# A change to a kernel

A Trainium2 kernel in raw Bass. Each change is traced through the code before it is run; then its result is given, and at the end why.

## The inputs

From the reference program:

~~~python
kernel_name = 'mk_lm_tower_d1_tok_ids768_r4_b79e98'
~~~

The reference program's inputs, by name, type and shape:

~~~text
x: int32 [2, 1024]
L0_tok_link_ids: int32 [8]
L0_tok_wte: float32 [50257, 192]
L0_tok_gamma: float32 [192]
L0_tok_beta: float32 [192]
L0_tok_W_proj: float32 [512, 192]
L0_tok_W_val: float32 [512, 192]
L0_tok_W_out: float32 [192, 512]
L0_tok_value_traces: float32 [8, 64, 64]
L0_attn_W_qkv: float32 [192, 576]
L0_attn_b_qkv: float32 [576]
L0_attn_W_proj: float32 [192, 192]
L0_attn_b_proj: float32 [192]
L0_attn_W_gp: float32 [192, 49]
L0_attn_alpha: float32 []
L0_ffn_phi: float32 [64, 16, 192]
L0_ffn_ln_g: float32 [64, 192]
L0_ffn_ln_b: float32 [64, 192]
L0_ffn_w1: float32 [64, 192, 384]
L0_ffn_b1: float32 [64, 384]
L0_ffn_w2: float32 [64, 384, 192]
L0_ffn_b2: float32 [64, 192]
~~~

## The kernel

This version passes the check below. Parts that the changes do not touch are left out, as marked.

~~~python
from contextlib import ExitStack
import concourse.bass as bass
from concourse import mybir
F32 = mybir.dt.float32
F32R = mybir.dt.float32r
I32 = mybir.dt.int32
ALU = mybir.AluOpType
ACT = mybir.ActivationFunctionType
AX = mybir.AxisListType.X
P = 128
def build(nc, a, out):
    NB, S = a["x"].shape
    D = a["L0_tok_wte"].shape[1]
# ... lines 14 to 19 left out
    DB = D - P
    Q = 64
    KT = S // P
    NT = NB * KT
# ... lines 24 to 29 left out
    NS = NE * NP
    ST = NS // P
    PAIRS = ST // 2
# ... lines 33 to 38 left out
    SCALE = float(D) ** -0.5
# ... lines 40 to 42 left out
    def sb(name, shape, dt=F32, where=None, side="left"):
        return (where or ctx).enter_context(nc.sbuf_tensor(name, shape, dt, side=side))
    def sem(name):
        return ctx.enter_context(nc.semaphore(name))
    with ctx:
        ident = sb("ident", [P, P])
# ... lines 49 to 57 left out
        mhalf = sb("mhalf", [P, 32])
# ... lines 59 to 64 left out
        rsC = sb("rsC", [P, NT])
        riC = sb("riC", [P, NT])
        nmC = sb("nmC", [P, NT])
        mxC = sb("mxC", [P, NT])
        zero = sb("zero", [P, 1])
        csq = sb("csq", [P, NB, ST])
# ... lines 71 to 76 stand in the diff
            X1L.append(sb(f"X1L{b}", [P, 2, S], F32R, where))
        def queries(b, where):
            for names, tile in ((qAh, "qAh"), (qAl, "qAl"), (qB, "qB"), (gD, "gD"), (gL, "gL"), (gP, "gP")):
                names.append(sb(f"{tile}{b}", [P, S], F32R, where))
        attn0, front0, tops = ExitStack(), ExitStack(), ExitStack()
        keys(0, attn0)
        XH = sb("XH", [P, 2, NB * SLOTS * Q], F32R, front0)
# ... lines 84 to 90 left out
        top = sb("top", [P, NS], where=tops)
        ctop = sb("ctop", [P, NS], where=tops)
# ... lines 93 to 96 left out
        XL = sb("XL", [P, 2, NB * SLOTS * Q], F32R, front1)
# ... lines 98 to 104 left out
        xs = sb("xs", [P, ST, 2 * P])
# ... lines 106 to 108 left out
        xsT = sb("xsT", [P, 2, NE, NB, NP])
# ... lines 110 to 125 left out
        idx = sb("idx", [P, NB * (KT + 1)], I32, front)
# ... lines 127 to 135 left out
        tok = sb("tok", [P, NB * (KT + 1), D], where=front)
# ... lines 137 to 169 left out
        uP = sb("uP", [P, NB, D], F32R, late)
# ... lines 171 to 197 left out
        AREA = 2 * S + S + KT * P + NB * D + KT * NS + 3 * NS + KT * XN + 8 * P
# ... lines 199 to 205 left out
        ys = sb("ys", [P, YR, NB, D])
        used = PB * P + 2 * HID + 2 * HC * P + YB * D + YR * NB * D
# ... lines 208 to 215 left out
        def bank(k, n=1):
            return ps[:, k:k + n, :].rearrange("p k c -> p (k c)")
        names = """ids_side ids_moved in_ids in_tok in_mix in_attn in_phi barrier v_chain a_chain p_chain x1l_zeroed   idx_ready
              mask_ready   cnt_ready wpt_ready setup_filled setup_taken
            ones_ready half_ready front_stats front_rstd xh_ready xT_filled xh_copied xl_ready q_filled q_squared
            q_normed q_fac qe_ready gram_done cprime_done cc_ready xm_ready update_done r1_ready traces_done
            tt_ready mix_done mm_ready xl_ones wn_ready h_filled h_stats h_rstd h_taken x1_ready x1T_filled
            x1h_ready x1l_ready pr_filled pr_taken g_gelu g_shifted g_exp gw_ready gwT_filled gwT_hi gwT_taken
            u_filled u_taken qp_filled qph_taken qpl_taken alpha_exp s_filled gw_filled s_copied z_ready e_ready
# ... lines 225 to 231 stand in the diff
        ys_stored = [sem(f"ys_stored{i}") for i in range(YB)]
        ys_loaded = [sem(f"ys_loaded{i}") for i in range(YR)]
        w1_loaded = [sem(f"w1_loaded{r}") for r in range(RING)]
        w2_loaded = [sem(f"w2_loaded{r}") for r in range(RING)]
        def loaded(g):
# ... lines 237 to 243 left out
        INNER = KT - 3
        PER_PASS = 2
        FIRST_PASS = KT + 1
        ON_POOL = [(0, 2), (0, 3), (0, 6), (0, 7), (1, 6), (1, 7)]
        ON_DVE = [(b, k) for b in range(NB) for k in range(KT) if (b, k) not in ON_POOL]
        def logit_bank(i):
            return 2 * (i % 2) if i < KT else 0
        def x2T_bank(i):
# ... lines 252 to 257 stand in the diff
            return lsr[:, k % 4 if b else k, :]
        def ls_free(eng, b, k):
            if b:
                eng.wait_ge(m["dispatched"], k + 1)
        def shifted(eng, b, k):
            if (b, k) in ON_POOL:
                eng.wait_ge(m["d_shifted"], ON_POOL.index((b, k)) + 1)
            else:
                eng.wait_ge(m["d_shifted_v"], ON_DVE.index((b, k)) + 1)
        def half_of(blk):
            b, hf = divmod(blk, S // 512)
            return b, slice(hf * 512, (hf + 1) * 512)
        def x2(i):
            return x2a[:, i, :] if i < KT else x2b[:, i - KT, :]
        def pass_tiles(s):
            if FIRST_PASS <= s < FIRST_PASS + KT // PER_PASS:
                return [PER_PASS * (s - FIRST_PASS) + k for k in range(PER_PASS)]
# ... lines 275 to 286 left out
        def store_half(eng, jj):
            o4 = out.rearrange("b (q k j) d -> b q j k d", k=KT, j=2)
            for i in range(0, NT, 4):
                b, k = divmod(i, KT)
                eng.wait_ge(m["yp_taken"], NT * (ST - 1) + i + 4)
                eng.dma_start(o4[b, :, jj, k:k + 4, :], res[jj * Q:(jj + 1) * Q, i:i + 4, :]).then_inc(m["stored"], 16)
        @block.sync
        def _(sp):
# ... lines 295 to 298 left out
            sp.dma_start(ident[:], a["c_ident"]).then_inc(m["in_ids"], 16)
            sp.dma_start(links[:], a["L0_tok_link_ids"].unsqueeze(0).broadcast_to([P, NL])).then_inc(m["in_tok"], 16)
            sp.dma_start(valid[:], a["c_valid"]).then_inc(m["in_tok"], 16)
            sp.dma_start(gam[:], a["L0_tok_gamma"].unsqueeze(0).broadcast_to([P, D])).then_inc(m["in_tok"], 16)
            sp.dma_start(bet[:], a["L0_tok_beta"].unsqueeze(0).broadcast_to([P, D])).then_inc(m["in_tok"], 16)
# ... lines 304 to 312 left out
            sp.dma_start(bproj[:], a["L0_attn_b_proj"].unsqueeze(0).broadcast_to([P, D])).then_inc(m["in_attn"], 16)
            sp.dma_start(aw[:, 0:1], a["L0_attn_alpha"].broadcast_to([P, 1])).then_inc(m["in_attn"], 16)
# ... lines 315 to 335 left out
            sp.wait_ge(m["pair_done"], PAIRS)
# ... lines 337 to 342 left out
            for g in range(NG - RING):
                sp.wait_ge(m["hid_filled"], g + 1)
# ... lines 345 to 350 left out
        def _(pool):
            pc = [0]
            def link(ins):
                pc[0] += 1
                ins.then_inc(m["p_chain"], 1)
                pool.wait_ge(m["p_chain"], pc[0])
            nc.gpsimd.memset(ones[:], 1.0).then_inc(m["ones_ready"], 1)
            link(nc.gpsimd.memset(mhalf[:], -0.5))
            nc.gpsimd.memset(XL[DB:P, 1, :].bitcast(F32), 1.0).then_inc(m["xl_ones"], 1)
            pool.wait_ge(m["idx_ready"], 1)
            def front_factors(b):
                t = slice(b * KT, (b + 1) * KT)
                pool.wait_ge(m["front_stats"], (b + 1) * KT)
                link(nc.gpsimd.tensor_scalar(ve[:, t], mv[:, t, 1], 1e-5, None, ALU.add))
                link(nc.gpsimd.tensor_tensor(rstd[:, t], ve[:, t], mhalf[:, 0:KT], ALU.pow))
                link(nc.gpsimd.tensor_tensor(nmr[:, t], mv[:, t, 0], rstd[:, t], ALU.mult))
                nc.gpsimd.tensor_scalar(nmr[:, t], nmr[:, t], -1.0, None, ALU.mult).then_inc(m["front_rstd"], 1)
            for i in range(NB * (KT + 1)):
# ... lines 369 to 371 left out
                nc.gpsimd.indirect_dma_start(
                    tok[:, i, :], None, a["L0_tok_wte"], bass.IndirectOffsetOnAxis(ap=idx[:, i:i + 1], axis=0)
                ).then_inc(gathered[i], 16)
            front_factors(1)
            pool.wait_ge(m["front_rstd"], NB)
            for b in range(NB):
                nc.gpsimd.memset(X1L[b][DB:P, 1, :].bitcast(F32), 1.0).then_inc(m["xl_ones"], 1)
            pool.wait_ge(m["xl_ones"], 1 + NB)
            def rsqrt(i, eps):
                link(nc.gpsimd.tensor_scalar(ve[:, i:i + 1], mv[:, i, 1:2], eps, None, ALU.add))
                return nc.gpsimd.tensor_tensor(rstd[:, i:i + 1], ve[:, i:i + 1], mhalf[:, 0:1], ALU.pow)
            def head_factors(i):
                pool.wait_ge(m["q_normed"], i + 1)
                link(nc.gpsimd.tensor_scalar(fac[:, i, :], ss[:, i, :], 1e-16, None, ALU.max))
                link(nc.gpsimd.tensor_tensor(fac[:, i, :], fac[:, i, :], mhalf[:, 0:HEADS], ALU.pow))
                nc.gpsimd.tensor_scalar(fac[:, i, :], fac[:, i, :], mask[:, i:i + 1], None, ALU.mult).then_inc(m["q_fac"], 1)
# ... lines 388 to 390 left out
            def ln_factors(i, eps, done):
                link(rsqrt(i, eps))
                nc.gpsimd.tensor_scalar(nmr[:, i:i + 1], mv[:, i, 0:1], rstd[:, i:i + 1], -1.0,
                                        ALU.mult, ALU.mult).then_inc(done, 1)
# ... lines 395 to 400 left out
            for b in range(NB):
                nc.gpsimd.memset(X1L[b][DB:P, 1, :].bitcast(F32), 0.0).then_inc(m["x1l_zeroed"], 1)
            pool.wait_ge(m["x1l_zeroed"], NB)
            link(nc.gpsimd.memset(x2a[:, :, 0:1], 1.0))
            nc.gpsimd.memset(X2L[DB:P, :, 1, :].bitcast(F32), 0.0).then_inc(m["ones_written"], 1)
            pool.wait_ge(m["ones_written"], 1)
            pool.wait_ge(m["ph_summed"], 1)
            link(nc.gpsimd.tensor_scalar(prs[:], pss[:], 1e-6, None, ALU.add))
            nc.gpsimd.tensor_tensor(prs[:].rearrange("p c k -> p (c k)"), prs[:].rearrange("p c k -> p (c k)"),
                                    mhalf[:, 0:2 * NP], ALU.pow).then_inc(m["ph_rsqrt"], 1)
# ... lines 411 to 434 stand in the diff
                        if n < 4:
# ... lines 436 to 442 stand in the diff
                shift(*x)
            for j in range(PAIRS):
                xs_factors(1, j)
            meet(pool, 2)
            def choose(g):
                if g >= PB:
                    pool.wait_ge(m["y_filled"], g - PB + 1)
                nc.gpsimd.tensor_copy(pick[:, g % PB, :].rearrange("p (e r) -> p e r", e=GE),
                                      sel[:, GE * g:GE * (g + 1)].bitcast(F32).unsqueeze(2).broadcast_to([P, GE, NB * NP])
# ... lines 452 to 454 left out
            for g in range(NG):
# ... lines 456 to 461 left out
                rows = slice((g % 2) * GE * NP, (g % 2 + 1) * GE * NP)
                y4 = ys_dram[g].rearrange("(j b s) d -> b j s d", b=NB, s=NP)
                for b in range(NB):
                    nc.gpsimd.dma_start(ys[rows, t % YR, b, :], y4[b]).then_inc(ys_loaded[t % YR], 16)
        @block.tensor
        def _(pe):
# ... lines 468 to 477 left out
            def permute(dst, src, n):
                for b in range(NB):
                    for jj in range(2):
                        last = mm(dst[jj * Q:(jj + 1) * Q, b * n:(b + 1) * n], ident[:, b * Q:(b + 1) * Q],
# ... lines 482 to 498 left out
            for name, lo, n in (("wpA", 0, P), ("wpB1", CB1, P), ("wpB2", CB2, DB + 2)):
                d = fill(name)
                for t in range(HP):
                    last = nc.tensor.transpose(d[0:n, t * P:(t + 1) * P], wpt[:, t, lo:lo + n], ident[:])
                filled(last)
            def prepare(name):
                if name in ("wqT", "wkT", "wvT3"):
# ... lines 506 to 508 left out
                    for c, (lo, n) in enumerate(((0, P), (P, DB))):
                        cols = slice(y * D + lo, y * D + lo + n)
                        nc.tensor.transpose(d[0:n, c * D:c * D + P], wqkA[:, cols], ident[:])
                        last = nc.tensor.transpose(d[0:n, c * D + P:(c + 1) * D], wqkB[:, cols], ident[0:DB, 0:DB])
# ... lines 513 to 523 left out
                elif name in ("tvA", "tvB"):
# ... lines 525 to 527 left out
                    for t in range(HP):
                        last = nc.tensor.transpose(d[0:n, t * P:(t + 1) * P], wv[:, t, lo:lo + n], ident[:])
                elif name in ("toA", "toB"):
                    n, rows = {"toA": (P, woA), "toB": (DB, woB)}[name]
                    d = fill(name)
                    for t in range(HP):
                        last = nc.tensor.transpose(d[:, t * n:(t + 1) * n], rows[:, t * P:(t + 1) * P], ident[0:n, 0:n])
# ... lines 535 to 541 left out
            def slots(b, s):
                lo = (b * SLOTS + s) * Q
                return slice(lo, lo + P)
            gram = bank(4)[:, 0:HP * DT].rearrange("p (t c) -> p t c", t=HP)
            cpr = bank(5)
            def tok_T(i):
# ... lines 548 to 551 left out
                nc.tensor.transpose(d[:, 0:P], xh[:, i % 3, 0:P], ident[:])
                nc.tensor.transpose(d[:, P:2 * P], xh[:, i % 3, P:P + 2 * DB], ident[:]).then_inc(m["xT_filled"], 1)
# ... lines 554 to 621 left out
            pe.wait_ge(m["wn_ready"], NB)
# ... lines 623 to 630 left out
            def x1_T(i):
# ... lines 632 to 636 left out
                nc.tensor.transpose(d[:, P:2 * P], x1t[:, i % 3, P:P + 2 * DB], ident[:]).then_inc(m["x1T_filled"], 1)
# ... lines 638 to 645 left out
            pe.wait_ge(m["xl_ones"], 1 + NB)
# ... lines 647 to 655 left out
            for blk in range(NT * P // 512):
                for c0, w in ((0, slice(0, P)), (1, slice(P, P + 2 * DB))):
# ... lines 658 to 668 left out
            for j in range(NT // 4):
                for q in range(4):
                    last = nc.tensor.transpose(bank(j)[:, q * P:(q + 1) * P], gw[:, 4 * j + q, :], ident[:])
                last.then_inc(m["gwT_filled"], 1)
            def phi_T(j):
# ... lines 674 to 677 left out
                for q in range(8):
                    last = nc.tensor.transpose(d[:, q * NE:(q + 1) * NE], phn[:, 8 * p8 + q, half * P:(half + 1) * P],
                                               ident[0:NE, 0:NE])
                last.then_inc(m["ph_filled"], 1)
            def beside_scores():
                for j in range(4):
                    phi_T(j)
                for b in range(NB):
# ... lines 686 to 693 left out
            pe.wait_ge(m["x1l_zeroed"], NB)
            def scores(i, held):
                b, k = divmod(i, KT)
                n = slice(k * P, (k + 1) * P)
                if i >= 1:
                    pe.wait_ge(m["s_copied"], i)
                if held:
                    pe.wait_ge(m["l_copied"], held[0] + 1)
                for hf in range(2):
                    d = bank(hf)
                    c = slice(hf * 512, (hf + 1) * 512)
# ... lines 705 to 712 left out
                if held:
                    pe.wait_ge(m["l_copied"], held[1] + 1)
                for hf in range(2):
                    d = bank(2 + hf)
                    c = slice(hf * 512, (hf + 1) * 512)
# ... lines 718 to 720 left out
            def turn(i):
# ... lines 722 to 725 left out
                else:
                    pe.wait_ge(m["ph_copied"], 4)
                    pe.wait_ge(m["u_taken"], NB)
                if i >= KT:
                    pe.wait_ge(m["x2l_ready"], min(KT, PER_PASS * (i - KT + 1)))
                for k in range(KT):
                    last = nc.tensor.transpose(bank(4 + k // 4)[:, (k % 4) * P:(k % 4 + 1) * P],
                                               zz[:, i % 2, k * P:(k + 1) * P], ident[:])
                    if k % 4 == 3:
                        last.then_inc(m["et_filled"], 1)
            def attend(i):
                b, k = divmod(i, KT)
                n = slice(k * P, (k + 1) * P)
# ... lines 739 to 750 left out
            def x2_T(i):
                pe.wait_ge(m["x2_ready"], i + 1)
                if 2 <= i < KT or i >= KT + 2:
                    pe.wait_ge(m["x2l_ready"], i - 1)
# ... lines 755 to 757 left out
                nc.tensor.transpose(d[:, 0:P], x2(i)[:, 1:1 + P], ident[:])
                nc.tensor.transpose(d[:, P:2 * P], x2(i)[:, 1 + P:1 + P + 2 * DB], ident[:]).then_inc(m["x2T_filled"], 1)
            def logits(i):
                pe.wait_ge(m["x2l_ready"], i + 1)
                if i == 0:
                    pe.wait_ge(m["ph_ready"], 1)
                if i < KT:
                    s = FIRST_PASS + i // PER_PASS
                    pe.wait_ge(m["z_ready"] if i % 2 else m["s_copied"], s + 1)
                elif i > KT:
                    pe.wait_ge(m["l_copied"], i)
                for hf in range(2):
                    d = bank(logit_bank(i) + hf)
                    c = slice(hf * 512, (hf + 1) * 512)
# ... lines 772 to 775 left out
                    mm(d, xHt[:, 1, :], phB[:, c], start=False, stop=False)
                    last = mm(d, xLt[:, 1, :], phB[:, c], start=False, stop=True)
                last.then_inc(m["l_filled"], 1)
            def dispatch(b, k, pairs):
                i = b * KT + k
# ... lines 781 to 787 stand in the diff
                for j in pairs:
                    for t in (2 * j, 2 * j + 1):
                        d = acc_bank(b, j)[:, (t % 2) * 256:(t % 2) * 256 + 1 + D]
# ... lines 791 to 796 stand in the diff
                    pe.wait_ge(m["xsT_ready"], j + 1)
                for half in range(2):
                    for t in (2 * j, 2 * j + 1):
                        last = nc.tensor.transpose(bank(4 + j)[:, half * 256 + (t % 2) * P:half * 256 + (t % 2 + 1) * P],
                                                   xs[:, t, half * P:(half + 1) * P], ident[:])
                last.then_inc(m["xsT_filled"], 1)
            for s in range(NT + 1):
# ... lines 804 to 814 left out
                if s == FIRST_PASS - 1:
# ... lines 816 to 822 left out
            for i in range(KT, NT):
# ... lines 824 to 826 left out
                k, half = divmod(i - KT, 2)
                last = dispatch(0, k, (2 * half, 2 * half + 1))
                if half:
                    last.then_inc(m["dispatched"], 1)
            for j in range(PAIRS):
# ... lines 832 to 841 stand in the diff
                    last = dispatch(1, k, (j,))
                last.then_inc(m["pair_done"], 1)
                if j >= 2:
                    xs_T(1, j - 2)
            xs_T(1, PAIRS - 2)
            xs_T(1, PAIRS - 1)
            meet(pe, 2)
            def hidden_bias(g):
                if g >= 1:
                    pe.wait_ge(m["hid_gelu"], g)
                pe.wait_ge(m["pick_ready"], g + 1)
                mm(bank(0)[:, 0:HID], pick[:, g % PB, :], bhl[:, 0:HID], start=True, stop=False, skip_group_check=True)
            def hidden(g):
# ... lines 855 to 862 left out
                last.then_inc(m["hid_filled"], 1)
            def hidden_T(g):
                pe.wait_ge(m["hid_gelu"], g + 1)
                if g >= 1:
                    pe.wait_ge(m["hT_ready"], g)
                for c in range(HC):
                    last = nc.tensor.transpose(bank(1)[:, c * P:(c + 1) * P], hs[:, g % 2, c:HID:HC], ident[:])
                last.then_inc(m["hT_filled"], 1)
# ... lines 871 to 874 left out
            def expert_out(g):
                r = g % RING
                pe.wait_ge(w2_loaded[r], loaded(g))
                pe.wait_ge(m["hT_ready"], g + 1)
# ... lines 879 to 883 left out
                last.then_inc(m["y_filled"], 1)
            def combine_T(u):
                t, b = divmod(u, NB)
                if u >= 1:
                    pe.wait_ge(m["cT_copied"], u)
                for k in range(KT):
                    last = nc.tensor.transpose(bank(3 + k // 4)[:, (k % 4) * P:(k % 4 + 1) * P],
                                               ec(b * KT + k)[:, t * P:(t + 1) * P], ident[:])
                last.then_inc(m["cT_filled"], 1)
            def combine(u):
                t, b = divmod(u, NB)
                pe.wait_ge(m["cT_copied"], u + 1)
                pe.wait_ge(ys_loaded[t % YR], 16 * 2 * NB * (t // YR + 1))
# ... lines 897 to 921 left out
        def _(act):
            sc = nc.scalar
            ac = [0]
            def link(ins):
                ac[0] += 1
                ins.then_inc(m["a_chain"], 1)
                act.wait_ge(m["a_chain"], ac[0])
            def normalise(i):
# ... lines 930 to 936 left out
                sc.activation(xh[:, i % 3, 0:D], tok[:, t, :], ACT.Identity, bias=nmr[:, i:i + 1], scale=rstd[:, i:i + 1])
                sc.activation(xh[:, i % 3, D:D + DB], tok[:, t, P:D], ACT.Identity, bias=nmr[:, i:i + 1],
                              scale=rstd[:, i:i + 1]).then_inc(m["xh_ready"], 1)
            def masked(i):
# ... lines 941 to 944 left out
                sc.activation(xm[:, i % 3, 0:D], xh[:, i % 3, 0:D], ACT.Copy, scale=mask[:, i:i + 1])
                sc.copy(xm[:, i % 3, D:D + 1], mask[:, i:i + 1]).then_inc(m["xm_ready"], 1)
            def hi_parts(i):
# ... lines 948 to 950 left out
                sc.copy(XH[:, :, lo:lo + P], bank(i % 2)[:, 0:2 * P].rearrange("p (h c) -> p h c", h=2)
                        ).then_inc(m["xh_copied"], 1)
            def squares(i):
# ... lines 954 to 956 left out
                sc.activation(sq[:, i % 2, :], q_bank(i), ACT.Square).then_inc(m["q_squared"], 1)
# ... lines 958 to 966 left out
            for t in range(0, HP, 2):
                last = sc.copy(mm_[:, t, :], bank(t // 2)[:, 0:D])
            last.then_inc(m["mm_ready"], 1)
            for s in range(NT + 6):
                if 4 <= s < NT + 4:
                    i = s - 4
                    act.wait_ge(m["x1T_filled"], i + 1)
                    sc.copy(X1H[i // KT][:, :, (i % KT) * P:(i % KT + 1) * P], bank(3 + i % 2)[:, 0:2 * P].rearrange("p (h c) -> p h c", h=2)
                            ).then_inc(m["x1h_ready"], 1)
                if 2 <= s < NT + 2:
# ... lines 977 to 981 left out
                    sc.activation(x1t[:, i % 3, 0:D], d[:, 0:D], ACT.Identity, bias=nmr[:, i:i + 1], scale=rstd[:, i:i + 1])
                    sc.activation(x1t[:, i % 3, D:D + DB], d[:, P:D], ACT.Identity, bias=nmr[:, i:i + 1],
                                  scale=rstd[:, i:i + 1]).then_inc(m["x1_ready"], 1)
                if s >= 6:
                    i = s - 6
                    act.wait_ge(m["pr_filled"], i + 1)
                    sc.copy(pr[:, i, :], bank(5 + i % 2)[:, 0:W2N]).then_inc(m["pr_taken"], 1)
            meet(act, 1)
            logit = pr[:, :, D:D + G]
            sc.activation(logit, logit, ACT.Gelu).then_inc(m["g_gelu"], 1)
            for j in range(2 * (NT * P // 512)):
# ... lines 993 to 995 left out
                sc.copy((qB if c0 else qAh)[b][:, n], bank(4 + j % 4)).then_inc(m["qph_taken"], 1)
                if j == 1:
                    act.wait_ge(m["g_shifted"], 1)
                    sc.activation(logit, logit, ACT.Exp).then_inc(m["g_exp"], 1)
                    sc.activation(aw[:, 1:2], aw[:, 0:1], ACT.Exp, scale=-1.0).then_inc(m["alpha_exp"], 1)
            for j in range(NT // 4):
                act.wait_ge(m["gwT_filled"], j + 1)
                b, c = half_of(j)
                sc.copy(gP[b][0:DB, c], bank(j)[0:DB, :])
                sc.copy(gD[b][:, c], bank(j)).then_inc(m["gwT_hi"], 1)
            def phi_parts(s):
                if s == 0:
                    for j in range(4):
                        half, p8 = divmod(j, 2)
                        act.wait_ge(m["ph_filled"], j + 1)
                        sc.copy(phT[:, half, :].rearrange("d (n p) -> d p n", p=NP)[:, 8 * p8:8 * p8 + 8, :],
                                bank(4 + j % 2).rearrange("d (p n) -> d p n", n=NE)).then_inc(m["ph_copied"], 1)
                if s == 1:
                    act.wait_ge(m["ph_copied"], 4)
                    act.wait_ge(m["u_filled"], NB)
                    sc.activation(phsq, phT[:], ACT.Square).then_inc(m["ph_squared"], 1)
                if s == 6:
                    act.wait_ge(m["ph_scaled"], 1)
                    sc.copy(phAh[:], phT[:, 0, :])
                    sc.copy(phB[:], phT[:, 1, :]).then_inc(m["ph_hi"], 1)
            def biased_scores(i):
# ... lines 1022 to 1024 left out
                sc.activation(scs[:], bank(0, 2), ACT.Identity, bias=pr[:, i, W2N - 1:W2N]).then_inc(m["s_copied"], 1)
            def exps(i):
                act.wait_ge(m["norm_ready"], i + 1)
                sc.activation(zz[:, i % 2, :], zz[:, i % 2, :], ACT.Exp, bias=nmx[:, i:i + 1],
                              accum_out=rsum[:, i:i + 1]).then_inc(m["e_ready"], 1)
            def turn(i):
# ... lines 1031 to 1033 left out
                sc.copy(et[:, 0:KT // 2, :].rearrange("p k c -> p (k c)"), bank(4)).then_inc(m["et_copied_a"], 1)
            def x2_tile(i):
# ... lines 1036 to 1038 left out
                def part(lo, n, at):
                    return sc.activation(x2(i)[:, at:at + n], res[:, i, lo:lo + n], ACT.Identity, bias=nmr[:, i:i + 1],
                                         scale=rstd[:, i:i + 1])
                part(0, D, 1)
                part(P, DB, 1 + D).then_inc(m["x2_ready"], 1)
            def x2_hi(i):
# ... lines 1045 to 1047 left out
                sc.copy(X2H[:, i % 2, :, :], bank(x2T_bank(i))[:, 0:2 * P].rearrange("p (h c) -> p h c", h=2)
                        ).then_inc(m["x2h_ready"], 1)
            def c_exps(i):
                act.wait_ge(m["lmax_ready"], i + 1)
                shifted(act, *divmod(i, KT))
                sc.activation(ec(i), ec(i), ACT.Exp, bias=nmC[:, i:i + 1],
                              accum_out=rsC[:, i:i + 1]).then_inc(m["c_exp"], 1)
# ... lines 1055 to 1067 stand in the diff
                    x2_tile(0)
                    x2_tile(1)
                if FIRST_PASS - 1 <= s < FIRST_PASS + KT // PER_PASS - 2:
                    x2_tile(2 * (s - FIRST_PASS + 2))
                    x2_tile(2 * (s - FIRST_PASS + 2) + 1)
                if s == FIRST_PASS - 1:
# ... lines 1074 to 1076 left out
                    if i + 2 < KT:
                        x2_hi(i + 2)
                if s == NT - 1:
                    x2_tile(KT)
                    x2_tile(KT + 1)
# ... lines 1082 to 1102 stand in the diff
                    act.wait_ge(m["hT_filled"], g - 1)
                sc.activation(hs[:, g % 2, :], bank(0)[:, 0:HID], ACT.Gelu).then_inc(m["hid_gelu"], 1)
            def c_turn(u):
                act.wait_ge(m["cT_filled"], u + 1)
                if u >= 2:
                    act.wait_ge(m["yp_filled"], KT * (u - 1))
                sc.copy(ct[:, u % 2].rearrange("p k c -> p (k c)"), bank(3, 2)).then_inc(m["cT_copied"], 1)
            gelus(0)
            for s in range(NG + LAG):
# ... lines 1112 to 1115 left out
                if s < NG:
                    act.wait_ge(m["y_ready"], s + 1)
                    sc.dma_start(ys_dram[s], ysb[:, s % YB, :]).then_inc(ys_stored[s % YB], 16)
            store_half(act, 1)
        @block.vector
        def _(dve):
            v = nc.vector
            vc = [0]
            def link(ins):
                vc[0] += 1
                ins.then_inc(m["v_chain"], 1)
                dve.wait_ge(m["v_chain"], vc[0])
            def bc(ap, shape):
                return ap.broadcast_to(shape)
# ... lines 1130 to 1132 left out
            v.tensor_copy(idx[:], bank(5)[:, 0:NB * (KT + 1)]).then_inc(m["idx_ready"], 1)
# ... lines 1134 to 1137 left out
            link(v.tensor_reduce(maskP[:], eq[:], AX, ALU.max))
            v.tensor_tensor(maskP[:], maskP[:], valid[:], ALU.mult).then_inc(m["ids_side"], 1)
# ... lines 1140 to 1142 left out
            v.tensor_reduce(msum[:], mask[:], AX, ALU.add).then_inc(m["ids_side"], 1)
            dve.wait_ge(m["ids_moved"], 3)
            link(v.tensor_scalar(cnt[:, 0:1], bank(3)[:, 0:1], float(HEADS), 1.0, ALU.mult, ALU.max))
            link(v.reciprocal(cnt[:, 1:2], cnt[:, 0:1]))
            v.tensor_scalar(cnt[:, 2:3], cnt[:, 1:2], -TRACE_DECAY * ERASE_LR, None, ALU.mult)
            v.tensor_scalar(cnt[:, 3:4], cnt[:, 1:2], TRACE_LR, None, ALU.mult).then_inc(m["cnt_ready"], 1)
            v.tensor_tensor(wpt[:, :, 0:D], wp[:], bc(gam[:].unsqueeze(1), [P, HP, D]), ALU.mult)
            v.tensor_tensor(wpt[:, :, D:D + DB], wp[:, :, P:D], bc(gam[:, P:D].unsqueeze(1), [P, HP, DB]), ALU.mult)
            link(v.tensor_tensor(wpt[:, :, CB2:CB2 + DB], wp[:, :, P:D], bc(gam[:, P:D].unsqueeze(1), [P, HP, DB]), ALU.mult))
            link(v.tensor_tensor(wp[:], wp[:], bc(bet[:].unsqueeze(1), [P, HP, D]), ALU.mult))
            v.tensor_reduce(wpt[:, :, CB2 + DB:CB2 + DB + 1], wp[:].unsqueeze(2), AX, ALU.add)
            v.tensor_reduce(wpt[:, :, CB2 + DB + 1:PC], wp[:].unsqueeze(2), AX, ALU.add).then_inc(m["wpt_ready"], 1)
# ... lines 1155 to 1161 left out
            def form_p(name, Ah, Al, B1, B2, n, copies=(None, None)):
                d = take(name)
                part = name[-2:]
                if part == "B1":
                    link(v.tensor_copy(B1[:], d[:, 0:n]))
                    taken(v.tensor_tensor(B1[DB:P, :], d[DB:P, 0:n], f(B1[DB:P, :]), ALU.subtract))
                elif part == "B2":
# ... lines 1169 to 1171 left out
                    link(v.tensor_tensor(B2[DB:DB + 2, :], d[DB:DB + 2, 0:n], f(B2[DB:DB + 2, :]), ALU.subtract))
                    taken(v.tensor_copy(B2[DB:DB + 1, :], d[DB:DB + 1, 0:n]))
                else:
# ... lines 1175 to 1177 left out
                    taken(v.tensor_tensor(Al[:], d[:, 0:n], f(Ah[:]), ALU.subtract))
            def receive(name):
                if name in ("wqT", "wkT", "wvT3"):
# ... lines 1181 to 1184 left out
                    scale = SCALE if y == 0 else 1.0
                    for c, n in enumerate((P, DB)):
                        v.tensor_scalar(w[0:n, c, 0:D], d[0:n, c * D:(c + 1) * D], scale, None, ALU.mult)
                        last = v.tensor_scalar(w[0:n, c, D:D + DB], d[0:n, c * D + P:(c + 1) * D], scale, None, ALU.mult)
                        if y != 1:
                            v.tensor_scalar(w[0:n, c, CB2:CB2 + DB], d[0:n, c * D + P:(c + 1) * D], scale, None, ALU.mult)
                            last = v.tensor_scalar(w[0:n, c, CB2 + DB:PC], bc(bcol[0:n, c, y:y + 1], [n, 2]), scale, None,
                                                   ALU.mult)
# ... lines 1193 to 1205 left out
                elif name == "bpA":
                    taken(v.tensor_scalar(bs[:, 0, :], take(name), cnt[:, 3:4], None, ALU.mult))
                else:
                    taken(v.tensor_scalar(bs[0:DB, 1, :], take(name)[0:DB, :], cnt[0:DB, 3:4], None, ALU.mult))
# ... lines 1210 to 1218 left out
            for r in range(2):
                rows = slice(r * DT, (r + 1) * DT)
                v.tensor_scalar(eyeP[rows, :], ident[rows, rows], TRACE_DECAY, None, ALU.mult)
            def lo_parts(i):
# ... lines 1223 to 1226 left out
                v.tensor_tensor(XL[:, 0, lo:lo + P], d[:, 0:P], f(XH[:, 0, lo:lo + P]), ALU.subtract)
# ... lines 1228 to 1240 left out
            def erase_q(i):
# ... lines 1242 to 1244 left out
                v.tensor_tensor(qe[:, i % 2, :].rearrange("p (h c) -> p h c", h=HEADS),
                                q_bank(i).rearrange("p (h c) -> p h c", h=HEADS),
                                bc(fac[:, i, :].unsqueeze(2), [P, HEADS, DT]), ALU.mult).then_inc(m["qe_ready"], 1)
# ... lines 1248 to 1282 left out
            dve.wait_ge(m["xl_ones"], 1 + NB)
# ... lines 1284 to 1303 left out
            v.tensor_tensor(logit, logit, bc(gm[:].unsqueeze(2), [P, NT, G]), ALU.subtract).then_inc(m["g_shifted"], 1)
            def q_lo(j):
# ... lines 1306 to 1311 left out
                else:
                    v.tensor_tensor(qAl[b][:, n], bank(4 + j % 4), f(qAh[b][:, n]), ALU.subtract).then_inc(m["qpl_taken"], 1)
# ... lines 1314 to 1320 left out
            v.tensor_tensor(gw[:, :, DB:DB + G], logit, bc(gs[:].unsqueeze(2), [P, NT, G]), ALU.mult).then_inc(m["gw_ready"], 1)
            dve.wait_ge(m["alpha_exp"], 1)
            link(v.tensor_scalar(aw[:, 2:3], aw[:, 1:2], 1.0, None, ALU.add))
            link(v.reciprocal(aw[:, 2:3], aw[:, 2:3]))
            link(v.tensor_tensor(aw[:, 3:4], aw[:, 1:2], aw[:, 2:3], ALU.mult))
            for j in range(2, 2 * (NT * P // 512)):
                q_lo(j)
            for j in range(NT // 4):
# ... lines 1329 to 1331 left out
                v.tensor_tensor(gL[b][:, c], d, f(gD[b][:, c]), ALU.subtract)
                v.tensor_tensor(gP[b][DB:P, c], d[DB:P, :], f(gD[b][DB:P, c]), ALU.subtract).then_inc(m["gwT_taken"], 1)
            def beside(s):
                if s == 0:
                    for b in range(NB):
                        d = bank(6 + b)[:, 0:D]
                        dve.wait_ge(m["u_filled"], b + 1)
                        link(v.tensor_scalar(uP[:, b, :], d, aw[:, 2:3], None, ALU.mult))
                        v.scalar_tensor_tensor(uP[DB:P, b, :], d[DB:P, :], aw[DB:P, 2:3], f(uP[DB:P, b, :]), ALU.mult,
                                               ALU.subtract).then_inc(m["u_taken"], 1)
                if s == 2:
                    dve.wait_ge(m["ph_squared"], 1)
                    v.tensor_reduce(pss[:], phsq.rearrange("d c (n p) -> d c p n", p=NP), AX, ALU.add
                                    ).then_inc(m["ph_summed"], 1)
                if s in (4, 5):
# ... lines 1347 to 1349 left out
                    last = v.tensor_tensor(w, w, bc(prs[:, s - 4, :].unsqueeze(1), [P, NE, NP]), ALU.mult)
                    if s == 5:
                        last.then_inc(m["ph_scaled"], 1)
                if s == 6:
# ... lines 1354 to 1356 left out
                    v.tensor_tensor(bhl[NE:P, :], bdup[NE:P, :], f(bhl[NE:P, :]), ALU.subtract).then_inc(m["bias_ready"], 1)
                if s == 7:
                    dve.wait_ge(m["ph_hi"], 1)
                    v.tensor_tensor(phAl[:], phT[:, 0, :], f(phAh[:]), ALU.subtract)
                if s == 8:
                    v.tensor_tensor(phB[DB:P, :], phT[DB:P, 1, :], f(phB[DB:P, :]), ALU.subtract).then_inc(m["ph_ready"], 1)
            def z_tile(i):
# ... lines 1364 to 1367 left out
                v.tensor_tensor_reduce(zz[:, i % 2, :], scs[:], bank(2, 2), 1.0, LOWEST, ALU.mult, ALU.max,
                                       zmx[:, i:i + 1]).then_inc(m["z_ready"], 1)
                dve.wait_ge(m["z_ready"], i + 1)
                v.tensor_scalar(nmx[:, i:i + 1], zmx[:, i:i + 1], -1.0, None, ALU.mult).then_inc(m["norm_ready"], 1)
# ... lines 1372 to 1376 left out
            def weight(i):
                dve.wait_ge(m["e_ready"], i + 1)
                link(v.reciprocal(rinv[:, i:i + 1], rsum[:, i:i + 1]))
                link(v.tensor_scalar(cn[:, i:i + 1], rinv[:, i:i + 1], aw[:, 3:4], None, ALU.mult))
            def finish(i):
# ... lines 1382 to 1384 left out
                v.scalar_tensor_tensor(res[:, i, :], d[:, 0:D], cn[:, i:i + 1], res[:, i, :], ALU.mult,
# ... lines 1386 to 1389 left out
            def x2_lo(i):
# ... lines 1391 to 1396 left out
                v.tensor_tensor(X2L[:, i % 2, 0, :], d[:, 0:P], f(X2H[:, i % 2, 0, :]), ALU.subtract)
                v.tensor_tensor(X2L[0:DB, i % 2, 1, :], d[0:DB, P:2 * P], f(X2H[0:DB, i % 2, 1, :]), ALU.subtract
                                ).then_inc(m["x2l_ready"], 1)
            def l_take(i):
                dve.wait_ge(m["l_filled"], i + 1)
                v.tensor_tensor_reduce(ec(i), bank(logit_bank(i), 2), bc(zero[:], [P, NS]), 1.0, LOWEST, ALU.add,
                                       ALU.max, mxC[:, i:i + 1]).then_inc(m["l_copied"], 1)
                dve.wait_ge(m["l_copied"], i + 1)
                v.tensor_scalar(nmC[:, i:i + 1], mxC[:, i:i + 1], -1.0, None, ALU.mult).then_inc(m["lmax_ready"], 1)
            def l_top(i):
# ... lines 1407 to 1409 left out
                if k == 1:
                    if b:
                        dve.wait_ge(m["ctop_ready"], b)
                    before = ec(i - 1)
                else:
                    dve.wait_ge(m["top_ready"], (KT - 1) * b + k - 1)
                    before = top[:]
                v.tensor_tensor(top[:], before, ec(i), ALU.max).then_inc(m["top_ready"], 1)
            def shift(b, k):
                dve.wait_ge(m["ctop_ready"], b + 1)
                ls_free(dve, b, k)
                v.tensor_tensor(ls(b, k), ec(b * KT + k), ctop[:], ALU.subtract).then_inc(m["d_shifted_v"], 1)
            v.memset(zero[:], 0.0)
            for s in range(NT + 1):
# ... lines 1424 to 1434 left out
                if s == FIRST_PASS - 1:
# ... lines 1436 to 1439 left out
                    if i + 2 < KT:
                        x2_lo(i + 2)
                    l_top(i)
                if s >= FIRST_PASS + KT // PER_PASS + 1:
                    for k in range(2):
# ... lines 1445 to 1452 stand in the diff
                acc = slot_sums(b, j)
                v.tensor_copy(csq[:, b, t], acc[:, :, 0])
                for q in (2 * j, 2 * j + 1):
                    last = v.bn_stats(xst6[:, b, q, :], acc[:, q % 2, 1:1 + D])
                link(last)
                v.tensor_tensor(csq[:, b, t], csq[:, b, t], csq[:, b, t], ALU.mult)
# ... lines 1459 to 1476 stand in the diff
                shape = [P, 2, 2 * EPT, NP]
                src = bank(4 + j).rearrange("d (h e s) -> d h e s", h=2, s=NP)
                dst = xsT[:, :, e, b, :]
                link(v.tensor_tensor(dst, src, bc(lnT[:, 0:2, e].unsqueeze(3), shape), ALU.mult))
                v.tensor_tensor(dst, dst, bc(lnT[:, 2:4, e].unsqueeze(3), shape), ALU.add).then_inc(m["xsT_ready"], 1)
            for i in range(KT, NT):
                l_take(i)
# ... lines 1484 to 1512 stand in the diff
                if g >= 2:
                    dve.wait_ge(m["y_filled"], g - 1)
                v.tensor_copy(hT[:, g % 2].rearrange("p c r -> p (c r)"), bank(1)[:, 0:HC * P]).then_inc(m["hT_ready"], 1)
            def y_turn(g):
                dve.wait_ge(m["y_filled"], g + 1)
# ... lines 1518 to 1520 left out
            def add_up(u):
                t, b = divmod(u, NB)
                for k in range(KT):
                    q, i = u * KT + k, b * KT + k
                    dve.wait_ge(m["yp_filled"], q + 1)
                    if t:
                        dve.wait_ge(m["yp_taken"], NT * (t - 1) + i + 1)
                    v.scalar_tensor_tensor(res[:, i, :], bank(5 + q % 3)[:, 0:D], riC[:, i:i + 1], res[:, i, :],
                                           ALU.mult, ALU.add).then_inc(m["yp_taken"], 1)
            for s in range(NG + LAG):
# ... lines 1531 to 1536 stand in the diff
          "L0_tok_W_out", "L0_tok_value_traces", "L0_attn_W_qkv", "L0_attn_b_qkv", "L0_attn_W_proj",
          "L0_attn_b_proj", "L0_attn_W_gp", "L0_attn_alpha", "L0_ffn_phi"]
EXPERTS = 4
def packed(ln_g, ln_b, w1, b1, w2, b2):
# ... lines 1541 to 1581 left out
~~~

## The check

Each version is built for the chip and then run in the instruction-level simulator with its race detector on. The run must end, and the outputs must be finite and agree with the reference within bounds. A version can fail by a data race, a semaphore race, a deadlock, NaN or inf, wrong values, a read of memory that it has not written, or a refusal by the build. The simulator fills memory that was never written with NaN and refuses most reads of bytes that still belong to an earlier tile.

## Change 1, to the kernel above

~~~diff
--- before.py
+++ after.py
@@ -71,6 +71,8 @@
         xst6 = sb("xst6", [P, NB, ST, 6])
         xmv = sb("xmv", [P, NB, ST, 2])
         xve = sb("xve", [P, NB, ST])
+        xnb = sb("xnb", [P, NB, ST])
+        colm = sb("colm", [P, ST])
         X1H, X1L, qAh, qAl, qB, gD, gL, gP = ([] for _ in range(8))
         def keys(b, where):
             X1H.append(sb(f"X1H{b}", [P, 2, S], F32R, where))
@@ -225,7 +227,7 @@
             et_filled et_copied_a et_copied_v o_filled o_taken norm_ready ph_filled ph_copied ph_squared ph_summed
             ph_rsqrt ph_scaled ph_hi f_stats f_rstd ph_ready ones_written x2_ready x2T_filled x2h_ready x2l_ready l_filled
             l_copied lmax_ready c_exp top_ready ctop_ready bias_ready pick_ready d_shifted d_shifted_v d_exp dispatched pair_done xs_stats
-            xs_rstd xs_norm xsT_filled xsT_ready hid_filled hid_gelu hT_filled hT_ready y_filled
+            xs_rstd top_turned col_max ctop_filled xs_norm xsT_filled xsT_ready hid_filled hid_gelu hT_filled hT_ready y_filled
             y_ready cT_filled cT_copied yp_filled yp_taken stored""".split()
         m = {n: sem(n) for n in names}
         gathered = [sem(f"gathered{i}") for i in range(NB * (KT + 1))]
@@ -252,6 +254,8 @@
             return 4 + i % 2 if i < KT else 2 + i % 2
         def acc_bank(b, j):
             return bank(j if b else 4 + j)
+        def slot_sums(b, j):
+            return acc_bank(b, j).rearrange("p (t c) -> p t c", c=256)
         def ec(i):
             return (ec1 if i >= KT else ec0)[:, i % KT, :]
         def ls(b, k):
@@ -411,24 +415,23 @@
             def x2_factors(i):
                 pool.wait_ge(m["f_stats"], i + 1)
                 ln_factors(i, 1e-5, m["f_rstd"])
-            def all_tokens_top(b):
-                pool.wait_ge(m["top_ready"], (KT - 1) * (b + 1))
-                if b:
-                    pool.wait_ge(m["d_shifted"], len([x for x in ON_POOL if x[0] == 0]))
-                    pool.wait_ge(m["d_shifted_v"], len([x for x in ON_DVE if x[0] == 0]))
+            def all_tokens_top():
+                pool.wait_ge(m["top_ready"], KT - 1)
                 nc.gpsimd.partition_all_reduce(ctop[:], top[:], P, bass.bass_isa.ReduceOp.max).then_inc(m["ctop_ready"], 1)
+                pool.wait_ge(m["ctop_ready"], 1)
+            def xs_factors(b, j):
+                t = slice(2 * j, 2 * j + 2)
+                pool.wait_ge(m["xs_stats"], PAIRS * b + j + 1)
+                link(nc.gpsimd.tensor_tensor(xve[:, b, t], xve[:, b, t], mhalf[:, 0:2], ALU.pow))
+                nc.gpsimd.tensor_tensor(xnb[:, b, t], xnb[:, b, t], xve[:, b, t], ALU.mult).then_inc(m["xs_rstd"], 1)
+            def shift(b, k):
                 pool.wait_ge(m["ctop_ready"], b + 1)
-            def shift(b, k):
                 ls_free(pool, b, k)
                 nc.gpsimd.tensor_tensor(ls(b, k), ec(b * KT + k), ctop[:], ALU.subtract).then_inc(m["d_shifted"], 1)
-            def xs_factors(b, j):
-                pool.wait_ge(m["xs_stats"], PAIRS * b + j + 1)
-                nc.gpsimd.tensor_tensor(xve[:, b, 2 * j:2 * j + 2], xve[:, b, 2 * j:2 * j + 2], mhalf[:, 0:2], ALU.pow
-                                        ).then_inc(m["xs_rstd"], 1)
             for s in range(1, NT + 1):
                 x2_factors(s - 1)
                 if s == FIRST_PASS + KT // PER_PASS - 1:
-                    all_tokens_top(0)
+                    all_tokens_top()
                 if s >= FIRST_PASS + KT // PER_PASS + 1:
                     for k in range(2):
                         n = 2 * (s - FIRST_PASS - KT // PER_PASS - 1) + k
@@ -436,7 +439,6 @@
                             shift(*ON_POOL[n])
             pool.wait_ge(m["et_filled"], 2 * NT)
             nc.gpsimd.memset(x2b[:, :, 0:1], 1.0).then_inc(m["ones_written"], 1)
-            all_tokens_top(1)
             for j in range(PAIRS):
                 xs_factors(0, j)
             for x in ON_POOL[4:]:
@@ -781,7 +783,7 @@
                 pe.wait_ge(m["d_exp"], i + 1)
                 if k == 0:
                     if b:
-                        pe.wait_ge(m["l_copied"], NT)
+                        pe.wait_ge(m["ctop_ready"], 2)
                         pe.wait_ge(m["ones_written"], 2)
                     else:
                         pe.wait_ge(m["o_taken"], NT)
@@ -791,6 +793,19 @@
                         last = mm(d, ls(b, k)[:, t * P:(t + 1) * P], x2(i)[:, 0:1 + D], start=(k == 0 and t % 2 == 0),
                                   stop=(k == KT - 1), skip_group_check=True)
                 return last
+            def top_T():
+                pe.wait_ge(m["l_copied"], NT)
+                pe.wait_ge(m["top_ready"], 2 * (KT - 1))
+                for t in range(ST):
+                    last = nc.tensor.transpose(bank(t // 4)[:, (t % 4) * P:(t % 4 + 1) * P], top[:, t * P:(t + 1) * P], ident[:])
+                last.then_inc(m["top_turned"], 1)
+            def top_row():
+                pe.wait_ge(m["col_max"], 1)
+                pe.wait_ge(m["x2l_ready"], NT)
+                for t in range(ST):
+                    last = mm(bank(2 + t // 4)[:, (t % 4) * P:(t % 4 + 1) * P], colm[:, t:t + 1].broadcast_to([P, P]), ident[:],
+                              start=True, stop=True)
+                last.then_inc(m["ctop_filled"], 1)
             def xs_T(b, j):
                 pe.wait_ge(m["xs_norm"], PAIRS * b + j + 1)
                 if b:
@@ -832,10 +847,15 @@
                 for k in range(KT // 2, KT):
                     last = dispatch(0, k, (j,))
                 last.then_inc(m["pair_done"], 1)
+                if j == 0:
+                    top_T()
+                if j == 1:
+                    top_row()
             dispatch(1, 0, range(PAIRS)).then_inc(m["dispatched"], 1)
+            dispatch(1, 1, range(PAIRS)).then_inc(m["dispatched"], 1)
             for j in range(PAIRS):
                 xs_T(0, j)
-            for k in range(1, INNER):
+            for k in range(2, INNER):
                 dispatch(1, k, range(PAIRS)).then_inc(m["dispatched"], 1)
             for j in range(PAIRS):
                 for k in range(INNER, KT):
@@ -1055,13 +1075,26 @@
             def d_exps(b, k):
                 shifted(act, b, k)
                 sc.activation(ls(b, k), ls(b, k), ACT.Exp).then_inc(m["d_exp"], 1)
-            SHIFTED = FIRST_PASS + KT // PER_PASS + 1
+            def windows(ap):
+                return bass.AP(ap.tensor, ap.offset, ap=[list(ap.ap[0]), [DB, 2], [1, P]])
+            def xs_norm(b, j):
+                act.wait_ge(m["xs_rstd"], PAIRS * b + j + 1)
+                if b:
+                    act.wait_ge(m["xsT_filled"], j + 1)
+                for q in (2 * j, 2 * j + 1):
+                    last = sc.activation(xs[:, q, :].rearrange("p (h c) -> p h c", h=2),
+                                         windows(slot_sums(b, j)[:, q % 2, 1:1 + D]), ACT.Identity,
+                                         bias=xnb[:, b, q:q + 1], scale=xve[:, b, q:q + 1])
+                last.then_inc(m["xs_norm"], 1)
             for s in range(NT + 1):
                 if s < NT:
                     biased_scores(s)
                 if s >= 1:
                     turn(s - 1)
                 phi_parts(s)
+                if s == NT - 1:
+                    d_exps(0, 0)
+                    d_exps(0, 1)
                 if s < NT:
                     exps(s)
                 if s == FIRST_PASS - 2:
@@ -1082,21 +1115,34 @@
                 if s == NT:
                     x2_hi(KT)
                     x2_hi(KT + 1)
-                if s >= SHIFTED:
-                    d_exps(0, 2 * (s - SHIFTED))
-                    d_exps(0, 2 * (s - SHIFTED) + 1)
             for i in range(KT, NT):
                 if i + 2 < NT:
                     x2_tile(i + 2)
+                if i == KT:
+                    d_exps(0, 2)
+                    d_exps(0, 3)
+                if i + 2 < NT:
                     x2_hi(i + 2)
-                k = 2 * (NT + 1 - SHIFTED) + i - KT
-                if k < KT:
-                    d_exps(0, k)
-                c_exps(i - KT)
+                if i > KT and i - KT + 3 < KT:
+                    d_exps(0, i - KT + 3)
+                if i > KT:
+                    c_exps(i - KT - 1)
+            act.wait_ge(m["ctop_filled"], 1)
+            act.wait_ge(m["d_shifted"], len([x for x in ON_POOL if x[0] == 0]))
+            act.wait_ge(m["d_shifted_v"], len([x for x in ON_DVE if x[0] == 0]))
+            sc.copy(ctop[:], bank(2, 2)).then_inc(m["ctop_ready"], 1)
             for k in range(KT):
                 d_exps(1, k)
+                if k % 2 == 0:
+                    xs_norm(0, k // 2)
+            c_exps(KT - 1)
+            for k in range(KT // 2):
                 c_exps(KT + k)
+            for j in range(PAIRS):
+                xs_norm(1, j)
             meet(act, 2)
+            for k in range(KT // 2, KT):
+                c_exps(KT + k)
             def gelus(g):
                 act.wait_ge(m["hid_filled"], g + 1)
                 if g >= 2:
@@ -1445,8 +1491,6 @@
                         n = 2 * (s - FIRST_PASS - KT // PER_PASS - 1) + k
                         if n < 4:
                             shift(*ON_DVE[n])
-            def slot_sums(b, j):
-                return acc_bank(b, j).rearrange("p (t c) -> p t c", c=256)
             def xs_stats(b, j):
                 t = slice(2 * j, 2 * j + 2)
                 dve.wait_ge(m["pair_done"], PAIRS * b + j + 1)
@@ -1459,18 +1503,9 @@
                 for q in (2 * j, 2 * j + 1):
                     last = v.bn_aggr(xmv[:, b, q, :], xst6[:, b, q, :])
                 link(last)
+                v.tensor_scalar(xnb[:, b, t], xmv[:, b, t, 0], -1.0, None, ALU.mult)
                 v.scalar_tensor_tensor(xve[:, b, t], csq[:, b, t], 1e-5, xmv[:, b, t, 1], ALU.mult, ALU.add
                                        ).then_inc(m["xs_stats"], 1)
-            def windows(ap):
-                return bass.AP(ap.tensor, ap.offset, ap=[list(ap.ap[0]), [DB, 2], [1, P]])
-            def xs_norm(b, j):
-                dve.wait_ge(m["xs_rstd"], PAIRS * b + j + 1)
-                if b:
-                    dve.wait_ge(m["xsT_filled"], j + 1)
-                for q in (2 * j, 2 * j + 1):
-                    last = v.tensor_scalar(xs[:, q, :].rearrange("p (h c) -> p h c", h=2), windows(slot_sums(b, j)[:, q % 2, 1:1 + D]),
-                                           xmv[:, b, q, 0:1], xve[:, b, q:q + 1], ALU.subtract, ALU.mult)
-                last.then_inc(m["xs_norm"], 1)
             def xsT_tiles(b, j):
                 dve.wait_ge(m["xsT_filled"], PAIRS * b + j + 1)
                 e = slice(2 * EPT * j, 2 * EPT * (j + 1))
@@ -1484,29 +1519,25 @@
                 if i + 2 < NT:
                     x2_lo(i + 2)
                 l_top(i)
-            for j in range(PAIRS - 1):
-                xs_stats(0, j)
+            xs_stats(0, 0)
+            dve.wait_ge(m["top_turned"], 1)
+            v.tensor_reduce(colm[:], bank(0, 2).rearrange("p (t c) -> p t c", c=P), AX, ALU.max).then_inc(m["col_max"], 1)
+            xs_stats(0, 1)
             shift(1, 0)
-            xs_norm(0, 0)
-            xs_stats(0, PAIRS - 1)
-            xs_norm(0, 1)
             shift(1, 1)
-            xs_norm(0, 2)
-            xs_norm(0, 3)
+            xs_stats(0, 2)
+            shift(1, 2)
+            xs_stats(0, 3)
+            shift(1, 3)
             for j in range(PAIRS):
-                shift(1, 2 + j)
                 xsT_tiles(0, j)
-            xs_stats(1, 0)
-            for j in range(1, PAIRS):
+                if j < 2:
+                    shift(1, 4 + j)
+            for j in range(PAIRS):
                 xs_stats(1, j)
-                xs_norm(1, j - 1)
-                if j >= 2:
-                    xsT_tiles(1, j - 2)
-            xs_norm(1, PAIRS - 1)
-            for j in (PAIRS - 2, PAIRS - 1):
-                xsT_tiles(1, j)
-            dve.wait_ge(m["c_exp"], NT)
-            v.reciprocal(riC[:], rsC[:])
+                if j >= 1:
+                    xsT_tiles(1, j - 1)
+            xsT_tiles(1, PAIRS - 1)
             meet(dve, 2)
             def h_turn(g):
                 dve.wait_ge(m["hT_filled"], g + 1)
@@ -1531,6 +1562,9 @@
                 if s < NG:
                     h_turn(s)
                     y_turn(s)
+                if s == 1:
+                    dve.wait_ge(m["c_exp"], NT)
+                    v.reciprocal(riC[:], rsC[:])
                 if s >= LAG:
                     add_up(s - LAG)
 INPUTS = ["x", "L0_tok_link_ids", "L0_tok_wte", "L0_tok_gamma", "L0_tok_beta", "L0_tok_W_proj", "L0_tok_W_val",
~~~

### Trace

1. The hunks in order.
 - Hunk 1 adds `xnb` [P, NB, ST] and `colm` [P, ST].
 - Hunk 2 adds semaphores `top_turned`, `col_max`, `ctop_filled`.
 - Hunk 3 hoists `slot_sums`.
 - Hunk 4 (Pool): `all_tokens_top` serves b=0 only, and `xs_factors` gains the `xnb` product.
 - Hunk 5 drops `all_tokens_top(1)`.
 - Hunk 6 (PE): `dispatch(1, 0)` waits `ctop_ready` 2.
 - Hunk 7 adds `top_T` (banks 0-1) and `top_row` (banks 2-3).
 - Hunk 8 calls them after pairs 0 and 1, and moves `dispatch(1, 1)` ahead of `xs_T(0, j)`.
 - Hunks 9-10 (ACT): `xs_norm` and the copy into `ctop` arrive; `d_exps` and `c_exps` are rescheduled.
 - Hunks 11-14 (DVE): `xs_norm` leaves, `col_max` is added, shifts are reordered, and `riC` moves to s == 1.

2. Constants. `scores` covers S in two halves of 512 and `turn` increments `et_filled` at k%4==3, with Pool waiting for 2 * NT. So KT=8, NB=2, NT=16. `logits` covers NS in two halves of 512, so ST=8 and PAIRS=4. INNER = KT - 3 = 5 and FIRST_PASS = 9.

3. Banks of the new maximum. Can `top_T` overwrite logits not yet read? `pe.wait_ge(m["l_copied"], NT)` says DVE has taken the last logits from banks 0-1, and `top_ready` 14 covers the seven `l_top` writes of each batch. `top_row` writes banks 2-3 after `x2l_ready` 16, which is DVE's last read there. ACT's `x2_hi` read precedes that in `x2_lo` only by lines left out (1391 to 1396). `dispatch(1, 0)` reuses banks 0-3 after `ctop_ready` 2, which ACT raises on its copy out of banks 2-3. That copy waits `ctop_filled`, which follows `col_max`. The reuse of all four banks is ordered.

4. Values. DVE reduces 8 transposed blocks of 128 tokens, so `colm[p, t]` is the maximum for slot 128t+p. `top_row` has stationary `colm[:, t:t+1]` broadcast and moving `ident`. TensorE computes lhsT.T @ rhs, giving out[m, n] = colm[n] on every row. Could `start=True` four times in one bank destroy something? The Trainium skill's PSUM page says `first_mm` clears bits, not data, and none of these four blocks is accumulated on later. The row is right.

5. Overwriting `ctop`. ACT waits `d_shifted` 4, for (0,2),(0,3),(0,6),(0,7), and `d_shifted_v` 4, for (0,0),(0,1),(0,4),(0,5). These are all eight b=0 readers. Batch 1 shifts wait `ctop_ready` 2. Both increments are chained through `top_ready` and the shifts, so no early count can satisfy the wait.

6. Normalisation on ACT. Are `xnb` and `xve` ready? DVE writes -mean to `xnb`, then `xve`, and signals `xs_stats`; DVE is a strict FIFO by the Trainium skill's PSUM page. Pool links the power, multiplies, then raises `xs_rstd`. ACT computes scale*x + bias = rstd*x - mean*rstd. The windows at 0 and DB with width P stay inside D = P + DB. ACT may read PSUM. This agrees with the old subtract-then-multiply.

7. First half of the `d_exps` order. At s=15 ACT does k=0,1; at i=8 k=2,3; at i=9..12 k=4..7. DVE shifted (0,0),(0,1) at s=14 and (0,4),(0,5) at s=15, and Pool did its four at the same steps. PE needs `d_exp` 1 to 4 at i=8..15 and 8 in the pair loop. Every count is reachable, so `pair_done` reaches 4.

8. `dispatched` on PE. For i=8..15, `divmod(i - KT, 2)` gives k=0..3, with one increment at each half==1: value 4. The pair loop's dispatches raise only `pair_done`. `dispatch(1, 0, ...)` makes 5 and `dispatch(1, 1, ...)` makes 6. Next comes `for j in range(PAIRS): xs_T(0, j)`, and only then `for k in range(2, INNER)`, whose first trip makes 7. Each `xs_T(0, j)` first does `pe.wait_ge(m["xs_norm"], PAIRS * b + j + 1)`, that is 1, 2, 3, 4.

9. The ACT loop `for k in range(KT)`, by hand:
 - k=0: `d_exps(1, 0)`, then `xs_norm(0, 0)`: xs_norm=1.
 - k=1: `d_exps(1, 1)`. PE now completes both early dispatches: dispatched=6.
 - k=2: `d_exps(1, 2)`, whose DVE shift follows `xs_stats(0, 2)`; then `xs_norm(0, 1)`: 2.
 - k=3: `d_exps(1, 3)`, after DVE's `xs_stats(0, 3)`.
 - k=4: `d_exps(1, 4)` needs DVE's `shift(1, 4)`, after `xsT_tiles(0, 0)`. `xsT_filled` 1 is met and dispatched 5 is met. Then `xs_norm(0, 2)`: 3.
 - k=5: `d_exps(1, 5)` needs `shift(1, 5)`, after `xsT_tiles(0, 1)`. `xsT_filled` 2 and dispatched 6 are met.
 - k=6: `d_exps(1, 6)` comes before `xs_norm(0, 3)`.

10. Does k=6 proceed? `shifted(act, 1, 6)` finds (1, 6) in ON_POOL at index 4 and waits `d_shifted` 5. Pool, past all four `xs_factors(0, j)`, runs `shift(1, 6)`: `ls_free` waits `dispatched` k + 1 = 7. PE stands at 6. It has done `xs_T(0, 0)`, `(0, 1)` and `(0, 2)`, and is at `xs_T(0, 3)`, waiting `xs_norm` 4. That fourth increment belongs to `xs_norm(0, 3)`, which ACT issues after `d_exps(1, 6)`.
 The cycle is ACT on `d_shifted` 5, Pool on `dispatched` 7, PE on `xs_norm` 4, and back to ACT.

11. Can another increment break it? DVE raises neither `d_shifted` nor `dispatched`, and it stops itself in `xsT_tiles(0, 3)` on `xsT_filled` 4. ACT waits in program order, so `xs_norm(0, 3)` cannot pass. The old order had `xs_norm` on DVE, apart from ACT's exponentials, so the edge from `d_exps(1, 6)` to the fourth `xs_norm` is new. Nothing closes the suspicion.

12. Remaining places. `riC` at s == 1 waits `c_exp` 16. ACT issues c_exps(12) to (15) after `meet(act, 2)` and before the gelus, so that wait would be met. `xs_norm(1, j)` waits `xsT_filled` j+1 before rewriting `xs`, and PE issues those transposes first. The new tensors take 64 + 32 bytes per partition, small growth.

13. Weighing. Steps 3 to 7 show ordered accesses and right values up to the stall. The cycle of step 10 depends only on program order and counts, so it holds on every schedule. The forecast is a hang, with ACT, Pool and PE waiting on one another in batch 1's sixth exponential.

Verdict before the run: it deadlocks (chance of passing: 3 in 100).

### Result

The version deadlocked.

~~~text
DeadlockException: Deadlock detected!
simulate(): machine quiescent with 57 timeline(s) still parked — deadlock:
  core 0 I-2657: parked on SemWait { wait: SyncWait { sync_type: semaphore, id: 210, ant_name: Some("xs_norm"), wait_mode: sem_ge_imm, wait_value: Some(4), wait_reg: None }, receive_overhead_ns: 29 }
  core 0 I-4418: parked on SemWait { wait: SyncWait { sync_type: semaphore, id: 200, ant_name: Some("d_shifted"), wait_mode: sem_ge_imm, wait_value: Some(5), wait_reg: None }, receive_overhead_ns: 8 }
[cut]
~~~

## Trying a fix

Step 10 found this cycle. In the message, I-2657 parked on `xs_norm` 4 is PE in `xs_T(0, 3)`; I-4418 parked on `d_shifted` 5 is ACT in `d_exps(1, 6)`. The rest is cut. ACT must issue all four `xs_norm(0, j)` before that exponential.

~~~diff
--- before.py
+++ after.py
@@ -1134,6 +1134,6 @@
             for k in range(KT):
                 d_exps(1, k)
-                if k % 2 == 0:
-                    xs_norm(0, k // 2)
+                if k < PAIRS:
+                    xs_norm(0, k)
             c_exps(KT - 1)
             for k in range(KT // 2):
~~~

The four normalisations now follow `d_exps(1, 0)` to `d_exps(1, 3)`. DVE issues each `xs_stats(0, k)` before `shift(1, k)`, and Pool's factors need nothing later, so `xs_norm` reaches 4. PE then passes `xs_T(0, 3)` and raises `dispatched` to 7, freeing Pool's `shift(1, 6)`. No count or space changes. The batch 1 tail, with `c_exps` after `meet(act, 2)`, has not yet run and may hide a race, but its printed waits appear reachable. Chance of passing: 86 in 100.

The patched version passed the check.

The pass confirms the cycle of step 10 and that no second fault stood behind it in the simulator; the patched version was not run on a chip. The patch cures the fault and gives up only the spacing of the four normalisations between exponentials. "ACT must issue all four" is too strong: PE could instead run `dispatch(1, 2)` ahead of the `xs_T(0, j)` loop, a place the code shows but no run tested.

## Why change 1 failed

The deciding rule comes from the code: a queue does not pass its own unmet wait, so every increment behind that wait is held as well. A chip would hang too (not run). The Trainium skill's page on debugging hangs lists an unsatisfiable set of semaphore waits as a cause.

Before the change DVE issued all four `xs_norm(0, j)` ahead of `shift(1, 2)`, and none of them waited on an ACT exponential of batch 1.

The trace in hindsight. The forecast was right, by the real cause. Step 10 decided it; step 8's count and the walk in step 9 hold on recount.

Step 13 is false in "batch 1's sixth exponential": k=6 is the seventh.

Step 3 left the order of the `x2_hi` read to unprinted lines. The patched version keeps the new maximum, the `ctop` copy and the ACT normalisation. Its pass clears them in the simulator only.

To carry over. When work that raises a semaphore moves to another engine's queue, or to another place in its own, walk that queue in order and check that no wait placed before each increment depends, through the other engines' counts, on that same increment.
